# A change to a kernel

A Trainium2 kernel in Tile. Each change is traced through the code before it is run; then its result is given, and at the end why.

## The inputs

From the reference program:

~~~python
kernel_name = 'mk_hybrid_d1_jaxref_r4_4eb8dd'
~~~

The reference program's inputs, by name, type and shape:

~~~text
L0_attn_a_x: float32 [4, 1024, 256]
L0_attn_a_Wq: float32 [256, 256]
L0_attn_a_Wk: float32 [256, 256]
L0_attn_a_Wv: float32 [256, 256]
L0_attn_a_Wo: float32 [256, 256]
L0_attn_b_w_qkv: float32 [768, 256]
L0_attn_b_w_fc: float32 [256, 256]
L0_attn_b_b_fc: float32 [256]
L0_attn_b_gamma: float32 [256]
L0_attn_b_beta: float32 [256]
L0_ffn_norm_scale: float32 [256]
L0_ffn_gate_w: float32 [256, 8]
L0_ffn_gate_b: float32 [8]
L0_ffn_mlp1_w: float32 [8, 256, 1024]
L0_ffn_mlp1_b: float32 [8, 1024]
L0_ffn_mlp2_w: float32 [8, 512, 256]
L0_ffn_mlp2_b: float32 [8, 256]
~~~

## The kernel

This version passes the check below. Parts that the changes do not touch are left out, as marked.

~~~python
from bisect import bisect_right
from contextlib import ExitStack
import concourse.bass as bass
import concourse.tile as tile
from concourse import mybir
from concourse.masks import make_identity
from concourse._compat import with_exitstack
F32 = mybir.dt.float32
F32R = mybir.dt.float32r
BF16 = mybir.dt.bfloat16
I32 = mybir.dt.int32
AF = mybir.ActivationFunctionType
# ... lines 13 to 15 left out
PSUM = bass.MemoryType.PSUM
# ... lines 17 to 21 left out
KC = 2
E = 8
I = 512
NI = I // P
RB = 2
BLK = RB * P
META = 5
ROW = D + META
BATCH_REGS = 4
class Lanes:
    def __init__(self):
        self.lanes = {}
    def add(self, lane, gen, parts, slots):
        self.lanes.setdefault(lane, []).append([gen, parts / slots, 0.0])
    def slot(self):
        for tasks in list(self.lanes.values()):
            if tasks:
                tasks[0][2] += tasks[0][1]
                while tasks and tasks[0][2] > 0.0:
                    parts = next(tasks[0][0], "end")
                    if parts == "end":
                        tasks.pop(0)
                    else:
                        tasks[0][2] -= parts or 1
    def finish(self, lane):
# ... lines 47 to 56 stand in the diff
    def __init__(self, *pools):
        self.pools, self.n = pools, 0
    def tile(self, *a, **k):
        self.n += 1
        return self.pools[self.n % len(self.pools)].tile(*a, **k)
class Net:
    ROUTE_PARTS = 60
    EARLY, EARLY_TILES = 12, {"1": 7, "2": 6}
    def __init__(self, ctx, tc, T, args):
        self.tc, self.nc, self.args = tc, tc.nc, args
        self.T = T
        self.NTT = T // 512
        self.CAP = T
        self.NBLK = 2 * T // BLK + E - 1
        self.USUAL = 2 * T // BLK + E // 2
        nc = tc.nc
        self.const = const = ctx.enter_context(tc.tile_pool(name="const", bufs=1))
        self.dram = ctx.enter_context(tc.tile_pool(name="dram", bufs=1, space=DRAM))
        ident = self.ident = const.tile([P, P], F32, tag="ident", name="ident")
        make_identity(nc, ident)
        self.neghalf = const.tile([P, 8], F32, tag="neghalf", name="neghalf")
        nc.gpsimd.memset(self.neghalf, -0.5)
    def moe_setup(self, early):
        nc, const, dram, T = self.nc, self.const, self.dram, self.T
        a = self.args
# ... lines 82 to 99 left out
        self.place = const.tile([P, E], F32, tag="place", name="place")
        nc.vector.tensor_scalar(self.place, self.region, -float(E * (self.CAP + BLK)), None, ALU.add)
        self.dest = const.tile([P, T // P], I32, tag="dest", name="dest")
        nc.gpsimd.iota(self.dest, pattern=[[P, T // P]], base=0, channel_multiplier=1)
# ... lines 104 to 120 left out
        nc.gpsimd.iota(pad[:, :, D : D + 1].bitcast(I32), pattern=[[0, RB], [0, 1]], base=T, channel_multiplier=1)
        nc.scalar.dma_start(out=self.pads.rearrange("(p j) c -> p j c", j=RB), in_=pad)
        self.slots = {}
        self.acc = {"1": dram.tile([T, D], F32, tag="acc1", name="acc1"), "2": a["out"].rearrange("b s d -> (b s) d")}
# ... lines 125 to 152 left out
        for at in range(len(pieces) + 1):
# ... lines 154 to 168 left out
    def route(self, r, tt, xt, pool, ps, ps_tag, alone=False, later=None):
        nc = self.nc
        nm = f"{r}_{tt}"
        NS = 4
        def small(tag, shape, dt=F32, **k):
            return pool.tile([P] + shape, dt, tag=f"r_{tag}", name=f"{tag}_{nm}", **k)
        st, mv = small("st", [NS, 6]), small("mv", [NS, 2])
# ... lines 176 to 181 left out
        vv, rs = small("vv", [2, NS]), small("rs", [2, NS])
# ... lines 183 to 190 left out
        rp, nmr = small("rp", [NS]), small("nmr", [2, NS])
        nc.vector.tensor_scalar(rp, rs[:, 0, :], 1.0, None, ALU.add)
# ... lines 193 to 195 left out
        pay = small("pay", [NS, ROW])
        uT = small("uT", [KC, NS * P])
# ... lines 198 to 203 left out
        def number():
            nc.vector.tensor_copy(
                pay[:, :, D : D + 1].bitcast(I32), self.dest[:, tt * NS : (tt + 1) * NS].unsqueeze(2)
            )
        def residual():
            for i in range(NS):
                nc.scalar.activation(
                    xt[:, i, :], xt[:, i, :], AF.Identity, bias=nmr[:, 0, i : i + 1], scale=rp[:, i : i + 1]
                )
                yield
            t0 = tt * NS * P
# ... lines 215 to 217 left out
            if tt >= self.EARLY_TILES[r]:
# ... lines 219 to 225 left out
        if alone:
            pg = ps.tile([P, NS, E], F32, tag=ps_tag, name=f"pg_{nm}")
            for i in range(NS):
                normalised(i, (nc.vector, nc.scalar)[i % 2])
            for i in range(NS):
                pt = ps.tile([P, KC, P], F32, tag=ps_tag, name=f"ptu_{nm}_{i}")
# ... lines 232 to 236 left out
        else:
# ... lines 238 to 241 left out
            yield from residual()
            for kc in range(KC):
                pt = ps.tile([P, NS, P], F32, tag=ps_tag, name=f"ptu_{nm}_{kc}")
# ... lines 245 to 250 left out
            pg = ps.tile([P, NS, E], F32, tag=ps_tag, name=f"pg_{nm}")
# ... lines 252 to 256 left out
        lg = small("lg", [NS, E])
        nc.vector.tensor_tensor(lg, pg, self.gb.unsqueeze(1).to_broadcast([P, NS, E]), ALU.add)
        yield
        hot = small("hot", [2, NS, E])
        top = []
        for k in range(2):
            m, c, oh = small(f"m{k}", [NS, 1]), small(f"c{k}", [NS, 1]), small(f"oh{k}", [NS, E])
# ... lines 264 to 275 left out
            if k == 0:
                rest = small("rest", [NS, E])
# ... lines 278 to 280 left out
        both = small("both", [NS + 1, E], BF16)
        nc.vector.memset(both[:, NS, :], 0.0)
        nc.vector.tensor_tensor(both[:, :NS, :], hot[:, 0, :, :], hot[:, 1, :, :], ALU.add)
        if alone:
            yield from residual()
        dm, ex = small("dm", [NS, 1]), small("ex", [NS, 1])
# ... lines 287 to 290 left out
        den = small("den", [NS, 1])
        nc.vector.tensor_scalar(den, ex, 1.0, None, ALU.add)
        yield
        pr = ps.tile([P, NS + 1, E], F32, tag=ps_tag, name=f"pr_{nm}")
# ... lines 295 to 301 left out
        at = small("at", [NS, E])
        nc.vector.tensor_tensor(at, pr[:, :NS, :], self.base.unsqueeze(1).to_broadcast([P, NS, E]), ALU.add)
        base = small("base", [E], bufs=2)
        nc.vector.tensor_tensor(base, pr[:, NS, :], self.base, ALU.add)
        self.base = base
        yield
        nc.vector.tensor_tensor(pay[:, :, D + 4 : D + 5], pay[:, :, D + 3 : D + 4], ex, ALU.mult)
        nc.vector.tensor_tensor(hot, hot, at.unsqueeze(1).to_broadcast([P, 2, NS, E]), ALU.mult)
        yield
        rowf, row = small("rowf", [2, NS]), small("row", [2, NS], I32)
        nc.vector.tensor_reduce(out=rowf, in_=hot, axis=AX.X, op=ALU.add)
        yield
        nc.vector.tensor_copy(row, rowf)
        yield 2
        def send():
            for k in range(2):
                for i in range(NS):
                    s = nc.gpsimd.indirect_dma_start(
                        out=self.slots[r], out_offset=bass.IndirectOffsetOnAxis(ap=row[:, k, i : i + 1], axis=0),
                        in_=pay[:, i, :], in_offset=None,
                    )
                    self.tc.declare_no_dep(s.ins, group=f"sl{r}", reason="each token has rows of its own")
                    self.tc.add_to_no_dep_group(f"sl{r}", s.ins)
                    if tt >= self.EARLY_TILES[r]:
                        self.tc.add_to_no_dep_group(f"late{r}", s.ins)
# ... lines 327 to 332 stand in the diff
            yield from send()
    def blocks(self, r, small, ps, ps_tag, nb, key, start, lo, hi):
        nc = self.nc
        tabi, tabe = self.tables[r]
        mat, end, first, has, tab = (
            small("mat", [E, E]), small("end", [E]), small("first", [E]), small("has", [E]), small("tab", [2])
        )
        nc.vector.tensor_tensor(
            mat, key.unsqueeze(1).to_broadcast([P, E, E]), key.unsqueeze(2).to_broadcast([P, E, E]), ALU.is_ge
# ... lines 342 to 362 stand in the diff
        nc.vector.tensor_tensor(tabi[:, 2, at:hi], tabe[0:1, at:hi], tabe[0:1, at - 2 : hi - 2], ALU.not_equal)
        return end, first
    def early_table(self, r, pool, ps, ps_tag):
        nc = self.nc
        tabi = self.tables[r][0]
        def small(tag, shape, dt=F32):
            return pool.tile([P] + shape, dt, tag=f"t_{tag}", name=f"te_{tag}_{r}")
        nb, nbi, key = small("nb", [E]), small("nbi", [E], I32), small("key", [E])
        nc.vector.tensor_tensor(nbi, self.base, self.region, ALU.subtract)
        nc.vector.tensor_scalar(nbi, nbi, BLK.bit_length() - 1, None, ALU.logical_shift_right)
# ... lines 373 to 379 stand in the diff
        self.gone = gone = small("gone", [E])
        nc.vector.tensor_scalar(first, first, float(self.EARLY), None, ALU.min)
        nc.vector.scalar_tensor_tensor(gone, end, float(self.EARLY), first, ALU.min, ALU.subtract)
        self.key = key = small("late_key", [E])
        nc.vector.tensor_scalar(key, end, float(self.EARLY), 16.0, ALU.is_ge, ALU.mult)
        nc.vector.tensor_tensor(key, key, gone, ALU.mult)
        nc.vector.tensor_tensor(key, key, self.rank, ALU.add)
        nc.vector.tensor_scalar(gone, gone, float(BLK), None, ALU.mult)
        yield
    def table(self, r, pool, ps, ps_tag):
        nc = self.nc
        tabi = self.tables[r][0]
        def small(tag, shape, dt=F32):
            return pool.tile([P] + shape, dt, tag=f"t_{tag}", name=f"t_{tag}_{r}")
        endi = small("endi", [E], I32)
        nc.vector.tensor_copy(endi, self.base)
        regs = nc.values_load_multi_w_load_instructions(
            endi[0:1, :], engines=[ET.SP], min_val=0, max_val=E * (self.CAP + BLK) - BLK,
            skip_runtime_bounds_check_because="an expert's region has a block more than it can be given",
        )[1]
        for e in range(E):
            s = nc.sync.dma_start(out=self.slots[r][bass.ds(regs[e], BLK), :], in_=self.pads)
# ... lines 402 to 414 stand in the diff
    def expert_weights(self, ctx):
        n = len(self.w1)
        pool = ctx.enter_context(self.tc.tile_pool(name=f"w{n}", bufs=1, side="right"))
        self.w1.append(pool.tile([P, 2, KC, 2 * I], F32R, tag="w1", name=f"w1_{n}"))
        self.w2.append(pool.tile([P, 2, NI, D], F32R, tag="w2", name=f"w2_{n}"))
    def first_weights(self, r):
        n = len(self.w1)
        tabi = self.tables[r][0]
        regs = self.nc.values_load_multi_w_load_instructions(
            tabi[0:1, 0, 0:n], engines=[ET.SP], min_val=0, max_val=E - 1,
            skip_runtime_bounds_check_because="the table is made with this bound",
        )[1]
        for i in range(n):
            for layer in range(2):
                self.load_weights(i, layer, bass.ds(regs[i], 1))
        self.nc.vector.memset(tabi[:, 2, 0:n], 0)
    def load_weights(self, n, layer, e):
        into, src = ((self.w1, self.w1s), (self.w2, self.w2s))[layer]
        self.nc.sync.dma_start(
            out=into[n].rearrange("p h k n -> p (h k n)").bitcast(F32),
            in_=src[e].rearrange("a p h k n -> p (a h k n)").bitcast(F32),
        )
    def experts(self, ctx, r, side):
        nc, tc = self.nc, self.tc
        tabi, tabe = self.tables[r]
        p2 = ctx.enter_context(tc.tile_pool(name=f"e{r}_2", bufs=2))
        p4 = ctx.enter_context(tc.tile_pool(name=f"e{r}_4", bufs=4))
        ps_h = ctx.enter_context(tc.tile_pool(name=f"e{r}_ph", bufs=3, space=PSUM))
        ps_t = ctx.enter_context(tc.tile_pool(name=f"e{r}_pt", bufs=2, space=PSUM))
        ps_y = ctx.enter_context(tc.tile_pool(name=f"e{r}_py", bufs=1, space=PSUM))
        NH = NI // 2
        st = [dict() for _ in range(self.NBLK)]
        regs = {}
        def load_regs(i, name, row, engines, hi):
            if i % BATCH_REGS == 0:
                n = min(BATCH_REGS, self.NBLK - i)
                regs[name] = nc.values_load_multi_w_load_instructions(
                    tabi[0:1, row, i : i + n], engines=engines, min_val=0, max_val=hi,
# ... lines 453 to 460 stand in the diff
                out=s["x"], in_=self.slots[r][bass.ds(row, BLK), :].rearrange("(p j) c -> p j c", j=RB)
            )
            if i < self.EARLY:
                tc.declare_no_dep(d.ins, group=f"late{r}", reason="rows of the tiles before")
        def load_w(i, layer):
            e = load_regs(i, f"e_sp{layer}", 0, [ET.SP], E - 1)
            new = load_regs(i, f"new{layer}", 2, [ET.SP], E - 1)
            with tc.If(new > 0):
                self.load_weights(i % 2, layer, bass.ds(e, 1))
            if layer:
                b2 = st[i]["b2"] = p4.tile([P, D], F32, tag="b2", name=f"b2_{r}_{i}")
                nc.sync.dma_start(
                    out=b2, in_=self.args["b2"][bass.ds(e, 1)].rearrange("a d -> (a d)").partition_broadcast(P)
                )
        def transpose_x(i):
            s = st[i]
            pt = s["pt"] = ps_t.tile([P, KC, BLK], F32, tag="xT", name=f"pxT_{r}_{i}")
            for kc in range(KC):
                for j in range(RB):
                    nc.tensor.transpose(
                        pt[:, kc, j * P : (j + 1) * P], s["x"][:, j, kc * P : (kc + 1) * P], self.ident
                    )
        def split_x(i):
            s = st[i]
            pt = s["pt"]
            xT = s["xT"] = p2.tile([P, 2, KC, BLK], F32R, tag="xT", name=f"xT_{r}_{i}")
            for kc in range(KC):
                nc.scalar.activation(xT[:, 0, kc], pt[:, kc], AF.Copy, scale=self.ns[:, kc : kc + 1])
            for kc in range(KC):
                nc.vector.scalar_tensor_tensor(
                    xT[:, 1, kc], pt[:, kc], self.ns[:, kc : kc + 1], xT[:, 0, kc].bitcast(F32),
                    ALU.mult, ALU.subtract,
                )
            e_dve = load_regs(i, "e_dve", 0, [ET.DVE], E - 1)
            s["b1"] = p2.tile([P, 2, NI], F32, tag="b1", name=f"b1_{r}_{i}")
            nc.vector.tensor_copy(s["b1"], self.b1[:, bass.ds(e_dve, 1)].rearrange("p a g n -> p (a g) n"))
        def row_weights(i):
            s = st[i]
            w = s["w"] = p4.tile([P, RB, 2], F32, tag="w", name=f"w_{r}_{i}")
            nc.gpsimd.tensor_scalar(w, s["x"][:, :, D + 1 : D + 3], tabe[:, i : i + 1], None, ALU.is_equal)
            nc.gpsimd.tensor_tensor(w, w, s["x"][:, :, D + 3 : D + 5], ALU.mult)
            nc.gpsimd.tensor_tensor(w[:, :, 0:1], w[:, :, 0:1], w[:, :, 1:2], ALU.add)
        def layer1(i, hf, g):
            s = st[i]
            w1 = self.w1[i % 2]
            ph = s["ph", hf, g] = ps_h.tile([P, NH, BLK], F32, tag="h", name=f"ph_{r}_{i}_{hf}{g}")
            for n in range(NH):
                c = g * I + (hf * NH + n) * P
                todo = [(hw, hx, kc) for hw, hx in ((0, 0), (1, 0), (0, 1)) for kc in range(KC)]
                for m, (hw, hx, kc) in enumerate(todo):
                    nc.tensor.matmul(
# ... lines 512 to 517 stand in the diff
                s["gl", hf] = p2.tile([P, 2, NH, BLK], F32, tag="gl", name=f"gl_{r}_{i}_{hf}")
            gl, ph = s["gl", hf], s["ph", hf, g]
            for n in range(NH):
                b1 = s["b1"][:, g, hf * NH + n : hf * NH + n + 1]
                if g == 0:
                    nc.vector.tensor_scalar(gl[:, g, n, :], ph[:, n, :], b1, 7.0, ALU.add, ALU.min)
                else:
                    nc.vector.tensor_scalar(gl[:, g, n, :], ph[:, n, :], b1, -6.0, ALU.add, ALU.max)
        def gate(i, hf):
            s = st[i]
            gl = s["gl", hf]
            sig = s["sig", hf] = p2.tile([P, NH, BLK], F32, tag="sig", name=f"sig_{r}_{i}_{hf}")
            nc.scalar.activation(sig, gl[:, 0], AF.Sigmoid, scale=1.702)
            nc.gpsimd.tensor_tensor(sig, gl[:, 0], sig, ALU.mult)
        def hidden(i, hf):
            s = st[i]
            gl = s["gl", hf]
            nc.vector.scalar_tensor_tensor(gl[:, 1], gl[:, 1], 8.0, s["sig", hf], ALU.min, ALU.mult)
        def split_h(i, hf):
            s = st[i]
            gl = s["gl", hf]
            hT = s["hT", hf] = p2.tile([P, 2, NH, BLK], F32R, tag=f"hT{hf}", name=f"hT_{r}_{i}_{hf}")
            nc.scalar.copy(hT[:, 0], gl[:, 1])
            nc.vector.tensor_tensor(hT[:, 1], gl[:, 1], hT[:, 0].bitcast(F32), ALU.subtract)
        def layer2(i):
            s = st[i]
            py = s["py"] = ps_y.tile([P, RB, D], F32, tag="y", name=f"py_{r}_{i}")
            for j in range(RB):
                for hf in range(2):
                    todo = [(hx, hw, n) for hx, hw in ((0, 0), (0, 1), (1, 0)) for n in range(NH)]
                    for m, (hx, hw, n) in enumerate(todo):
                        nc.tensor.matmul(
                            py[:, j], s["hT", hf][:, hx, n, j * P : (j + 1) * P],
# ... lines 551 to 556 stand in the diff
            nc.vector.tensor_tensor(y, s["py"], s["b2"].unsqueeze(1).to_broadcast([P, RB, D]), ALU.add)
        def scale(i):
            s = st[i]
            for j in range(RB):
                nc.scalar.mul(s["y"][:, j], s["y"][:, j], s["w"][:, j, 0:1])
        def store(i):
            s = st[i]
            for j in range(RB):
                d = nc.gpsimd.indirect_dma_start(
                    out=self.acc[r],
                    out_offset=bass.IndirectOffsetOnAxis(ap=s["x"][:, j, D : D + 1].bitcast(I32), axis=0),
                    in_=s["y"][:, j], in_offset=None, compute_op=ALU.add, bounds_check=self.T - 1, oob_is_err=False,
                )
                tc.declare_no_dep(d.ins, group=f"y{r}_{i}", reason="different rows of one block")
                tc.add_to_no_dep_group(f"y{r}_{i}", d.ins)
                if i < self.EARLY:
# ... lines 573 to 582 stand in the diff
                if i == lo + 2:
                    for j in range(lo, lo + 2):
                        load_w(j, 0)
                        load_w(j, 1)
            for s in range(lo - 2, hi + 2):
                if lo + AHEAD <= s + AHEAD < hi:
                    load(s + AHEAD)
                up, now, prev = lo <= s + 2 < hi, lo <= s + 1 < hi, lo <= s < hi
                if up:
                    transpose_x(s + 2)
                if lo <= s - 1 < hi:
                    weigh(s - 1)
                if up:
# ... lines 596 to 602 stand in the diff
                    scale(s - 1)
                    store(s - 1)
                if prev:
                    hidden(s, 1)
                if now:
                    layer1(s + 1, 0, 1)
                    bias(s + 1, 0, 1)
                if prev:
                    split_h(s, 1)
                if now:
                    layer1(s + 1, 1, 0)
                    bias(s + 1, 1, 0)
                    gate(s + 1, 1)
                    hidden(s + 1, 0)
                    layer1(s + 1, 1, 1)
                    bias(s + 1, 1, 1)
                    split_h(s + 1, 0)
                    row_weights(s + 1)
                    if s + 3 < hi:
# ... lines 622 to 628 stand in the diff
        with tc.manual_schedule(engines={ET.PE, ET.DVE, ET.Activation}):
            go(0, USUAL)
            n_all = nc.values_load_multi_w_load_instructions(
                tabi[0:1, 0, self.NBLK : self.NBLK + 1], engines=list(mybir.ALL_ENGINES), min_val=0,
                max_val=self.NBLK, skip_runtime_bounds_check_because="no more blocks can be needed",
# ... lines 634 to 640 stand in the diff
        NH, NT = S // TB, S // P
        main = ExitStack()
        def pool(name, bufs, ctx=main, **k):
            return ctx.enter_context(tc.tile_pool(name=name, bufs=bufs, **k))
        kept = pool("a_k", 2, ctx)
        ps_k = pool("a_ps_k", 2, ctx, space=PSUM)
        wp = pool("a_w", 1)
        p2 = pool("a_2", 2)
        pe = pool("a_es", 14)
        ps_s = pool("a_ps_s", 3, space=PSUM)
        ps_x = Banks(ps_k, pool("a_ps_x", 2, space=PSUM))
        ps_v = pool("a_ps_v", 1, space=PSUM)
        xs, res = {}, {}
        def load_x(into, tag, b, h):
            into[b, h] = (first if into is xs else kept).tile([P, NS, D], F32, tag=tag, bufs=2, name=f"{tag}_{b}_{h}")
            nc.sync.dma_start(
                out=into[b, h], in_=a["x"][b, h * TB : (h + 1) * TB, :].rearrange("(n p) d -> p n d", p=P)
            )
        w, raw = {}, {}
        def load_w(name):
            w[name] = (kept if name == "wo" else first).tile([P, 2, KC, D], F32R, tag=name, bufs=1, name=f"{name}_sb")
            raw[name] = pe.tile([P, KC, D], F32, tag="es", name=f"{name}_raw")
            nc.scalar.dma_start(out=raw[name], in_=a[name])
        def split_w(name):
            nc.scalar.copy(w[name][:, 0], raw[name])
# ... lines 666 to 749 left out
        def turn(b, h, how):
            xn = xs.pop((b, h))
# ... lines 752 to 759 left out
        def project(b, h, j, mc, how):
# ... lines 761 to 764 left out
            yield from passes(
                pp, lambda l, kc: w[name][:, l, kc, mc * P : (mc + 1) * P], lambda r, kc: xT[:, r, kc, :], 2
            )
            sg = first.tile([P, 2, TB], F32R, tag="sg", bufs=2, name=f"sg_{nm}")
# ... lines 769 to 776 left out
        def prepare(b):
            for h in range(NH):
                yield from norm(b, h)
            yield
            yield
            for h in range(NH):
                yield from turn(b, h, "")
                if b + 1 < B:
                    load_x(xs, "x", b + 1, h)
                for j in range(2):
                    for mc in range(2):
                        yield from project(b, h, j, mc, "")
        def prepare_v(b, h):
            xT = xTs.pop((b, h))
            nm = f"a{b}_{h}"
            for i2 in range(NS // 2):
                pv = ps_x.tile([P, 2, D], F32, tag="x", name=f"pv_{nm}_{i2}")
                for i in range(2):
                    t = 2 * i2 + i
                    yield from passes(
# ... lines 797 to 804 left out
        held = {}
# ... lines 806 to 831 left out
        MAXIMA = (11, 27)
        def fits(u, b, g, half):
            n = b * NG + g
            return held.get(("q", u % Q_SLOTS)) == u and all(
                held.get(("k", n % K_SLOTS, h)) == n for h in range(half + 1)
# ... lines 837 to 841 left out
        def maxima(u, b, g, half):
            q, k = slots(u, b, g, half)
            mx = p2.tile([P, NS, 2, 2], F32, tag="mx", name=f"mx_{u}")
            if half:
                first = p2.tile([P, NS, 2, 2], F32, tag="first", name=f"first_{u}")
            left = MAXIMA[half]
            for q4 in range(NS):
# ... lines 849 to 851 left out
                for par in range(2):
                    for hh in range(2):
                        if half:
                            pm = ps_x.tile([P, TB], F32, tag="x", name=f"pm_{u}_{q4}_{par}{hh}_0")
                            nc.tensor.matmul(pm, q[:, 2 * par + hh, qs], k[:, hh, 0:TB], start=True, stop=True)
                            nc.vector.tensor_reduce(
                                out=first[:, q4, par, hh : hh + 1], in_=pm, axis=AX.X, op=ALU.max
                            )
                            left -= 1
# ... lines 861 to 869 left out
                        if at == pack - 1:
# ... lines 871 to 879 left out
                            left -= 1
                            if left:
                                yield
            if half:
                nc.vector.tensor_tensor(mx, mx, first, ALU.max)
# ... lines 885 to 911 left out
        def scores(u, b, g, half, kb, j):
# ... lines 913 to 928 left out
            if at == pack - 1:
                last = nc.scalar.activation(es, sc, AF.Exp)
                if diag:
                    last = nc.gpsimd.affine_select(
# ... lines 933 to 935 left out
                es_by.setdefault((u, kb), []).append(last.ins.name)
            return es[:, at, :]
        def values(u, b, g, half, kb, es):
# ... lines 939 to 952 left out
            if kb == nkb - 1:
                oT = p2.tile([P, TB], F32, tag="oT", name=f"oT_{u}")
                nc.scalar.copy(oT, avs.pop(u))
                after.append(lambda: normalise(u, b, g, half, oT))
        def normalise(u, b, g, half, oT):
# ... lines 958 to 971 left out
            if g == NG - 1:
                side.add("finish", finish(b, half), 17, FIN if (b, half) == (B - 1, 0) else 40)
        def finish(b, half):
            nm = f"o{b}_{half}"
            ps = ps_x if b < B - 1 else ps_k
            for _ in range(4):
                yield
            oT = kept.tile([P, 2, KC, TB], F32R, tag="xT", name=f"oT2_{nm}")
            for kc in range(KC):
                pt = ps.tile([P, NS, P], F32, tag="x", name=f"pt_{nm}_{kc}")
                for i in range(NS):
                    nc.tensor.transpose(
                        pt[:, i, :], o_tok[b, half][:, i, kc * P : (kc + 1) * P], self.ident
                    )
                split(oT[:, :, kc, :], pt.rearrange("p n t -> p (n t)"), f"{nm}_{kc}", "fast" if b == B - 1 else "")
                yield
            for _ in range(2):
                yield
            for i2 in range(NS // 2):
                py = ps.tile([P, 2, D], F32, tag="x", name=f"py_{nm}_{i2}")
                for i in range(2):
                    t = 2 * i2 + i
                    yield from passes(
                        py[:, i, :], lambda l, kc: oT[:, l, kc, t * P : (t + 1) * P],
                        lambda r, kc: w["wo"][:, r, kc, :], 3,
                    )
                x2 = res[b, half][:, 2 * i2 : 2 * i2 + 2, :]
                nc.vector.tensor_tensor(x2, py, x2, ALU.add)
            side.add(
                "route", done(b, half, res.pop((b, half)), ps, send_late if (b, half) == (B - 1, NH - 1) else send), self.ROUTE_PARTS - 8, RTE if (b, half) == (B - 1, 0) else ROUTE
            )
            yield
        def send(gen):
            side.add("send", gen, 8, 24)
        def send_late(gen):
            side.add("late", gen, 1, 10**9)
# ... lines 1008 to 1013 left out
        side = Lanes()
        LEAD = 40
        after = []
# ... lines 1017 to 1027 left out
        def ahead(n):
            nonlocal made
            while made < n and loaded() and next(chunks, "end") != "end":
# ... lines 1031 to 1088 left out
        late = []
        step = 0
        with tc.manual_schedule():
            start()
        side.add("prepare", prepare_v(0, 1), 8, 8)
        for u, unit in enumerate(units):
# ... lines 1095 to 1106 left out
            for kb in range(NS * (half + 1)):
                at = step % STEPS
# ... lines 1109 to 1111 left out
                if at == (2 if b else 10) and b + 1 < B:
                    zero_rows(b + 1, nc.gpsimd)
                    side.add("prepare", prepare(b + 1), NH * (NORM + 14) + 2, HPG * (SLOT_AT - at) - 2)
                if at == SLOT_AT and b + 1 < B:
                    side.finish("prepare")
                    load_k(NG * (b + 1))
                    load_q(UB * (b + 1))
                    for h in range(NH):
                        side.add("prepare", prepare_v(b + 1, h), 8, HPG * (STEPS - SLOT_AT) // NH - 1)
                if at == SLOT_AT and b == 0:
                    side.add("background", *background())
                if at == 0 and b:
                    side.finish("prepare")
                if at == 0 and b == B - 1:
                    side.finish("background")
                    freed()
                now, after[:] = after[:], []
                es = []
                for j in range(HPG):
                    es.append(scores(u, *unit, kb, j))
                    if j % 2:
                        t = step + j / HPG
                        ahead(min(int(sum(MAXIMA) * t / (3 * NS)) + LEAD, 7 * t + 14))
                    side.slot()
                for f in now:
                    f()
                late.append((u, *unit, kb, es))
                if len(late) > 2:
                    values(*late.pop(0))
                step += 1
        while late:
            values(*late.pop(0))
# ... lines 1144 to 1154 stand in the diff
        NH = S // TB
        def pool(ctx, name, bufs, **k):
            return ctx.enter_context(tc.tile_pool(name=name, bufs=bufs, **k))
        wp = pool(tail, "b_w", 1)
        px = pool(tail, "b_x", 8)
        pt1 = pool(tail, "b_t", 2)
        ph = pool(head, "b_h", 2, side="right")
        ps_k = pool(tail, "b_ps_k", 2, space=PSUM)
        main = ExitStack()
        ps_s = pool(main, "b_ps_s", 2, space=PSUM)
        ps_x = Banks(ps_k, pool(main, "b_ps_x", 2, space=PSUM))
        m = ph.tile([P, 2, KC, D], F32R, tag="m", bufs=1, name="b_m")
        w2 = ph.tile([P, KC, D], F32, tag="w2", bufs=1, name="b_w2")
        vecs = {}
        def weights():
            qkv = ph.tile([P, 3 * KC, D], F32, tag="xT", name="b_qkv")
            nc.sync.dma_start(out=qkv, in_=a["wqkv"])
            fc = ph.tile([P, KC, D], F32, tag="qT", bufs=3, name="b_fc_w")
            nc.sync.dma_start(out=fc, in_=a["wfc"])
            for name in ("b_fc", "gamma", "beta"):
                vecs[name] = wp.tile([P, D], F32, tag=name, name=f"{name}_sb")
                nc.sync.dma_start(out=vecs[name], in_=a[name].partition_broadcast(P))
            for n, (l, r) in enumerate(((qkv[:, 0:KC], qkv[:, KC : 2 * KC]), (qkv[:, 2 * KC :], fc))):
                pw = ps_x.tile([P, KC, D], F32, tag="x", name=f"pw_{n}")
                for dc in range(KC):
# ... lines 1180 to 1214 left out
        def scaled(dst, src, nm):
            rs, nmr = norms.pop(nm)
# ... lines 1217 to 1224 left out
        def load(b, h):
            x = xs[b, h] = px.tile([P, NS, D], F32, tag="x", name=f"b_x_{b}_{h}")
            source(b, h, x)
        def norm(b, h):
            xb = xbs[b, h] = px.tile([P, NS, D], F32, tag="xb", bufs=5, name=f"xb_{b}_{h}")
            yield from scaled(xb, xs[b, h], f"x{b}_{h}")
# ... lines 1231 to 1268 left out
        def prepare(b):
            yield from norm(b, 0)
            yield from stats(xs[b, 1], f"x{b}_1")
            yield from turn(b, 0)
            yield from norm(b, 1)
            yield 1.5
            yield from project(b, 0)
            yield from turn(b, 1)
# ... lines 1277 to 1280 left out
            yield from project(b, 1)
            yield from values(b)
            if b + 1 < B:
                yield from stats(xs[b + 1, 0], f"x{b + 1}_0")
        PREPARE = 30
        exps = []
        def scores(b, h):
            den = pt1.tile([P, NS], F32, tag="den", name=f"den_{b}_{h}")
            for i in range(NS):
                sc = ps_s.tile([P, S], F32, tag="s", name=f"sc_{b}_{h}_{i}")
                nmax = pt1.tile([P, 1], F32, tag="nmax", bufs=4, name=f"nmax_{b}_{h}_{i}")
                for kh in range(NH):
# ... lines 1293 to 1295 left out
                    )):
                        if kh == 0 and n == 0:
                            numerators()
# ... lines 1299 to 1302 left out
            def total():
                numerators()
# ... lines 1305 to 1308 left out
                yield from finish(b, h, rsum)
            side.add("finish", total(), 16, SLOTS)
        def numerators():
            while exps:
                sc, nmax, den = exps.pop(0)
                nc.scalar.activation(sc, sc, AF.Exp, bias=nmax, accum_out=den)
        def finish(b, h, rsum):
            x, xb = xs.pop((b, h)), xbs.pop((b, h))
            for i in range(NS):
                nc.vector.scalar_tensor_tensor(
                    xb[:, i, :], zs[b], rsum[:, i : i + 1], xb[:, i, :], ALU.mult, ALU.add
                )
                yield 0.5
            yield from stats(xb, f"h{b}_{h}")
            yield from scaled(xb, xb, f"h{b}_{h}")
            nc.vector.tensor_tensor(xb, xb, bcast(vecs["gamma"]), ALU.mult)
            yield 3
            nc.vector.tensor_tensor(x, x, xb, ALU.add)
            yield 1
            side.add("route", done(b, h, x, ps_x if b < B - 1 else ps_k, send if b < B - 1 else send_late), ROUTE, SLOTS - (4 if b == B - 2 else 0))
        def send(gen):
            side.add("send", gen, 8, SLOTS)
        def send_late(gen):
            side.add("late", gen, 1, 10**9)
        ROUTE = self.ROUTE_PARTS - 8
        side = Lanes()
        SLOTS = 4 * NS
        for h in range(NH):
            load(0, h)
        for _ in stats(xs[0, 0], "x0_0"):
            pass
        weights()
        for _ in prepare(0):
            pass
        for b in range(B):
            if b + 1 < B:
                side.add("prepare", prepare(b + 1), PREPARE, NH * SLOTS)
            for h in range(NH):
                for _ in scores(b, h):
                    side.slot()
# ... lines 1349 to 1357 stand in the diff
    ctx: ExitStack, tc, x, wq, wk, wv, wo, wqkv, wfc, b_fc, gamma, beta, norm_scale, gate_w, gate_b, w1, b1, w2, b2, out
):
    nc = tc.nc
    B, S, _ = x.shape
    TB = 512
    NH = S // TB
    net = Net(
        ctx, tc, B * S,
        dict(
            x=x, wq=wq, wk=wk, wv=wv, wo=wo, wqkv=wqkv, wfc=wfc, b_fc=b_fc, gamma=gamma, beta=beta,
            norm_scale=norm_scale, gate_w=gate_w, gate_b=gate_b, w1=w1, b1=b1, w2=w2, b2=b2, out=out,
        ),
    )
    net.tables = {
        r: (
            net.const.tile([1, 3, net.NBLK + 1], I32, tag=f"tabi{r}", name=f"tabi_{r}"),
            net.const.tile([P, net.NBLK], F32, tag=f"tabe{r}", name=f"tabe_{r}"),
        )
        for r in "12"
    }
    def rows(t, b, h):
        t0 = b * S + h * TB
        return t[t0 : t0 + TB].rearrange("(n p) d -> p n d", p=P)
    with ExitStack() as c:
        first = ExitStack()
        fp = first.enter_context(tc.tile_pool(name="a_first", bufs=1, side="right"))
        net.moe_setup(fp)
        rp = c.enter_context(tc.tile_pool(name="rt1", bufs=1))
        net.route_start("1", rp)
        def freed():
            first.close()
            net.expert_weights(ctx)
        side = net.attention_a(
# ... lines 1391 to 1397 stand in the diff
            net.experts(e, "1", side)
    head = ExitStack()
    with ExitStack() as c:
        rp = c.enter_context(tc.tile_pool(name="rt2", bufs=2))
        net.route_start("2", rp)
# ... lines 1403 to 1409 stand in the diff
def _laid_out(inputs):
    import numpy as np
    a = {k.removeprefix("L0_"): np.asarray(v) for k, v in inputs.items()}
    def chunked(w):
        return w.reshape(-1, P, w.shape[1]).transpose(1, 0, 2)
    E, D, F = a["ffn_mlp1_w"].shape
    NI = F // 2 // P
    w1 = a["ffn_mlp1_w"].reshape(E, D // P, P, F // 2, 2).transpose(0, 2, 1, 4, 3).reshape(E, P, D // P, F)
    b1 = a["ffn_mlp1_b"].reshape(E, NI, P, 2).transpose(2, 0, 3, 1)
    w2 = a["ffn_mlp2_w"].reshape(E, NI, P, D).transpose(0, 2, 1, 3)
    laid = {
        "x": a["attn_a_x"],
        "wq": chunked(a["attn_a_Wq"].T),
        "wk": chunked(a["attn_a_Wk"].T),
        "wv": chunked(a["attn_a_Wv"].T),
        "wo": chunked(a["attn_a_Wo"].T),
        "wqkv": chunked(a["attn_b_w_qkv"]),
        "wfc": chunked(a["attn_b_w_fc"].T),
        "b_fc": a["attn_b_b_fc"],
        "gamma": a["attn_b_gamma"],
        "beta": a["attn_b_beta"],
        "norm_scale": a["ffn_norm_scale"].reshape(-1, P).T,
        "gate_w": chunked(a["ffn_gate_w"]),
        "gate_b": a["ffn_gate_b"],
        "w1": w1,
# ... lines 1435 to 1438 left out
    return {k: np.ascontiguousarray(v) for k, v in laid.items()}
def kernel(**inputs):
    import concourse.bacc as _bacc
    from concourse.bass_utils import run_bass_kernel_spmd as _run
    nc = _bacc.Bacc("TRN2", target_bir_lowering=False, num_devices=1)
    arrays, args = {}, []
    for name, a in _laid_out(inputs).items():
# ... lines 1446 to 1457 left out
~~~

## The check

Each version is built for the chip and then run in the instruction-level simulator with its race detector on. The run must end, and the outputs must be finite and agree with the reference within bounds. A version can fail by a data race, a semaphore race, a deadlock, NaN or inf, wrong values, a read of memory that it has not written, or a refusal by the build. The simulator fills memory that was never written with NaN and refuses most reads of bytes that still belong to an earlier tile. Tile gives a tile its slot at its first write; tiles of one tag take their slots in the order in which the code first writes them, while other ready work may be reordered; a deadlock over slots is found when the kernel is built.

## Change 1, to the kernel above

~~~diff
--- before.py
+++ after.py
@@ -47,10 +47,11 @@
         for gen, _, _ in self.lanes.pop(lane, []):
             for _ in gen:
                 pass
-    def step(self, lane):
-        tasks = self.lanes.get(lane)
-        while tasks and next(tasks[0][0], "end") == "end":
-            tasks.pop(0)
+    def each(self, *lanes):
+        for lane in lanes:
+            tasks = self.lanes.get(lane)
+            while tasks and next(tasks[0][0], "end") == "end":
+                tasks.pop(0)
     def busy(self, *lanes):
         return any(self.lanes.get(lane) for lane in lanes)
 class Banks:
@@ -327,6 +328,8 @@
                     yield
         if tt == self.EARLY_TILES[r] - 1:
             yield from self.early_table(r, pool, ps, ps_tag)
+        if tt == self.T // 512 - 1:
+            yield from self.table(r, pool, ps, ps_tag)
         if later:
             later(send())
         else:
@@ -342,21 +345,26 @@
         )
         nc.vector.tensor_tensor(mat, mat, nb.unsqueeze(1).to_broadcast([P, E, E]), ALU.mult)
         nc.vector.tensor_reduce(out=end, in_=mat, axis=AX.X, op=ALU.add)
+        yield
         nc.vector.tensor_tensor(first, end, nb, ALU.subtract)
         nc.vector.tensor_scalar(mat[:, 0], end, self.blk, None, ALU.is_le)
         nc.vector.scalar_tensor_tensor(has, first, self.blk, mat[:, 0], ALU.is_le, ALU.subtract)
+        yield
         nc.vector.tensor_tensor(mat[:, 0], has, self.rank, ALU.mult)
         nc.vector.scalar_tensor_tensor(mat[:, 1], first, -float(BLK), start, ALU.mult, ALU.add)
         nc.vector.tensor_tensor(mat[:, 1], mat[:, 1], has, ALU.mult)
+        yield
         nc.vector.tensor_reduce(out=tab, in_=mat[:, 0:2], axis=AX.X, op=ALU.add)
         nc.vector.scalar_tensor_tensor(tab[:, 1:2], self.blk, float(BLK), tab[:, 1:2], ALU.mult, ALU.add)
         pads = float(E * (self.CAP + BLK))
         nc.vector.tensor_scalar(tab[:, 1:2], tab[:, 1:2], pads, pads, ALU.add, ALU.min)
+        yield
         pe = ps.tile([P, P], F32, tag=ps_tag, name=f"pe_tab_{r}{lo}")
         nc.tensor.matmul(pe, tab[:, 0:1].to_broadcast([P, P]), self.ident, start=True, stop=True)
         nc.vector.tensor_scalar(tabe[:, lo:hi], pe[:, : hi - lo], 1.0, None, ALU.max)
         pt = ps.tile([1, P], F32, tag=ps_tag, name=f"pt_tab_{r}{lo}")
         nc.tensor.matmul(pt, tab[:, 1:2], self.ident, start=True, stop=True)
+        yield
         nc.vector.tensor_copy(tabi[:, 1, lo:hi], pt[:, : hi - lo])
         nc.vector.tensor_scalar(tabi[:, 0, lo:hi], tabe[0:1, lo:hi], -1.0, float(E), ALU.mult, ALU.add)
         at = max(lo, 2)
@@ -373,7 +381,7 @@
         nc.vector.tensor_copy(nb, nbi)
         yield
         nc.vector.scalar_tensor_tensor(key, nb, float(E), self.rank, ALU.mult, ALU.add)
-        end, first = self.blocks(r, small, ps, ps_tag, nb, key, self.place, 0, self.EARLY)
+        end, first = yield from self.blocks(r, small, ps, ps_tag, nb, key, self.place, 0, self.EARLY)
         nc.vector.memset(tabi[:, 2, 0:2], 1)
         self.first_weights(r)
         yield
@@ -402,13 +410,16 @@
             self.tc.declare_no_dep(s.ins, group=f"sl{r}", reason="rows that no token has")
             for group in ("sl", "late"):
                 self.tc.add_to_no_dep_group(f"{group}{r}", s.ins)
+        yield
         nb, nbi, start = small("nb", [E]), small("nbi", [E], I32), small("start", [E])
         nc.vector.tensor_tensor(start, self.region, self.gone, ALU.add)
         nc.vector.scalar_tensor_tensor(nbi, self.base, float(BLK - 1), start, ALU.add, ALU.subtract)
+        yield
         nc.vector.tensor_scalar(nbi, nbi, BLK.bit_length() - 1, None, ALU.logical_shift_right)
         nc.vector.tensor_copy(nb, nbi)
         nc.vector.tensor_tensor(start, self.place, self.gone, ALU.add)
-        self.blocks(r, small, ps, ps_tag, nb, self.key, start, self.EARLY, self.NBLK)
+        yield
+        yield from self.blocks(r, small, ps, ps_tag, nb, self.key, start, self.EARLY, self.NBLK)
         n_all = small("n_all", [1])
         nc.vector.tensor_reduce(out=n_all, in_=nb, axis=AX.X, op=ALU.add)
         nc.vector.tensor_scalar(tabi[:, 0, self.NBLK : self.NBLK + 1], n_all[0:1], float(self.EARLY), None, ALU.add)
@@ -453,8 +464,17 @@
                     skip_runtime_bounds_check_because="the table is made with this bound",
                 )[1]
             return regs[name][i % BATCH_REGS]
+        count = 0
+        def beside():
+            nonlocal count
+            count += 1
+            side.each("finish", "route", *(["late"] if count % 3 == 0 else []))
         def load(i):
             s = st[i]
+            if i == self.EARLY:
+                print("left", {k: len(v) for k, v in side.lanes.items()}, count)
+                for lane in ("finish", "route", "late"):
+                    side.finish(lane)
             row = load_regs(i, "row", 1, [ET.SP], E * (self.CAP + BLK))
             s["x"] = p4.tile([P, RB, ROW], F32, tag="x", bufs=8, name=f"x_{r}_{i}")
             d = nc.sync.dma_start(
@@ -512,6 +532,7 @@
                         ph[:, n, :], w1[:, hw, kc, c : c + P], s["xT"][:, hx, kc, :],
                         start=(m == 0), stop=(m == len(todo) - 1),
                     )
+                beside()
         def bias(i, hf, g):
             s = st[i]
             if g == 0:
@@ -551,6 +572,7 @@
                             self.w2[i % 2][:, hw, hf * NH + n, :],
                             start=(hf == 0 and m == 0), stop=(hf == 1 and m == len(todo) - 1),
                         )
+                    beside()
         def weigh(i):
             s = st[i]
             y = s["y"] = p4.tile([P, RB, D], F32, tag="y", bufs=3, name=f"y_{r}_{i}")
@@ -573,10 +595,6 @@
                     tc.declare_no_dep(d.ins, group=f"late_acc{r}", reason="tokens of the tiles before")
             st[i] = None
         AHEAD = 5
-        sends = 8 * (self.T // 512 - self.EARLY_TILES[r])
-        def send(s):
-            if s >= self.EARLY - AHEAD - sends // 2:
-                side.step("late")
         def go(lo, hi):
             for i in range(lo, min(lo + AHEAD, hi)):
                 load(i)
@@ -596,7 +614,6 @@
                     split_x(s + 2)
                 if now:
                     layer1(s + 1, 0, 0)
-                    send(s)
                     bias(s + 1, 0, 0)
                     gate(s + 1, 0)
                 if lo <= s - 1 < hi:
@@ -622,7 +639,6 @@
                         load_w(s + 3, 0)
                 if prev:
                     layer2(s)
-                    send(s)
                     if s + 2 < hi:
                         load_w(s + 2, 1)
         USUAL = self.USUAL
@@ -634,7 +650,7 @@
             )[1][0]
             with tc.If(n_all > USUAL):
                 go(USUAL, self.NBLK)
-    def attention_a(self, ctx, first, done, background, freed, last):
+    def attention_a(self, ctx, first, done, background, freed):
         nc, tc, a = self.nc, self.tc, self.args
         B, S, H, DK = 4, 1024, 16, 16
         HPG, NG, TB, NS = 4, 4, 512, 4
@@ -1144,11 +1160,9 @@
         while after:
             flush()
         main.close()
-        for lane in ("finish", "route", "send"):
-            side.finish(lane)
-        last(ps_k)
+        side.finish("send")
         return side
-    def attention_b(self, head, tail, source, done, last):
+    def attention_b(self, head, tail, source, done):
         nc, tc, a = self.nc, self.tc, self.args
         B, S = 4, 1024
         TB, NS = 512, 4
@@ -1349,9 +1363,7 @@
             side.finish("prepare")
         head.close()
         main.close()
-        for lane in ("finish", "route", "send"):
-            side.finish(lane)
-        last(ps_k)
+        side.finish("send")
         return side
 @with_exitstack
 def hybrid_block_kernel(
@@ -1391,7 +1403,6 @@
             c, fp,
             lambda b, h, t, ps, later: net.route("1", b * NH + h, t, rp, ps, "x", (b, h) == (B - 1, NH - 1), later),
             lambda: (net.moe_prep(fp), net.PREP_PARTS, 4 * 96), freed,
-            lambda ps: net.table("1", rp, ps, "x"),
         )
         net.expert_weights(ctx)
         with ExitStack() as e:
@@ -1403,7 +1414,6 @@
         side = net.attention_b(
             head, c, lambda b, h, t: nc.sync.dma_start(out=t, in_=rows(net.acc["1"], b, h)),
             lambda b, h, t, ps, later: net.route("2", b * NH + h, t, rp, ps, "x", (b, h) == (B - 1, NH - 1), later),
-            lambda ps: net.table("2", rp, ps, "x"),
         )
         with ExitStack() as e:
             net.experts(e, "2", side)
~~~

### Trace

1. The diff, in order.
   - `Lanes.step` becomes `each(*lanes)`: one part of each named lane per call.
   - `route` runs `self.table` when `tt == 7` (T = 4096). It uses tags `t_*` and PSUM tag `x`.
   - `blocks` gains five yields and becomes a generator. `early_table` and `table` use `yield from`.
   - `experts` gains `beside()` after each `layer1` and after each `j` of `layer2`. At `load(12)` there is a print, and the lanes are finished.
   - The old `send(s)` calls go.
   - `attention_a` and `attention_b` lose `last` and now finish only lane `send`. Work in `finish` and `route` survives into `experts`.

2. Generator plumbing. `end, first = yield from self.blocks(...)` receives `return end, first`. In `table`, the yields sit inside a generator driven by `yield from self.table(...)`. `each` tests `tasks` before `next`, and an absent lane gives None, which ends the loop. When the last `finish` task ends, `next` returns "end" and the task is popped, and the next task is then advanced. Nothing is lost here.

3. Is the table complete before the blocks past 12 read it? `load_regs` reads batches of four, so i = 8..11 is the last early batch. `load(12)` finishes `finish`, `route` and `late` in that order before `load_regs(12, "row", ...)`. A finish task adds its route, and the route adds its send, so the order covers the chain. `load_w(12, ...)` is traced later still. The `n_all` read follows `go(0, USUAL)` with USUAL = 32 + 4 = 36, after that point. `tabe[:, i]` for i < 12 is written by the early table.

4. Is the early table complete before `load(0)`? For r = "2" it belongs to tt = 5, which is (b, h) = (2, 1). Its finish lane is paced at 16 parts over 16 slots during scores(3, 0). Its route is paced at 52 parts over 12 slots during scores(3, 1), leaving four slots of slack, about 17 parts, for five new yields. For r = "1" it belongs to tt = 6, (3, 0), and the constants FIN and RTE are in left-out lines. If that route did not end, its `send` task would be queued after `side.finish("send")` and `each` never names `send`. This stays open and cannot be settled from the print.

5. PSUM space. `ps_k` keeps 2 banks. `ps_h` has 3 tiles of [128, 2, 256] F32 = 2048 B, so 3 banks. `ps_t` has 2 and `ps_y` has 1. The total is 8, as before the change, so it fits exactly. That fit also means the six expert banks are precisely the ones `main` gave up in `attention_b`: `ps_s` with 2 tiles of [128, 1024] F32 = 4096 B = 4 banks, and the closed half of `ps_x` with 2.

6. Does surviving work touch tiles of the closed pools in attention A? The `after` list is flushed before `main.close()`. `finish(3, half)` takes `ps_k`, `kept` tiles and `w["wo"]`, which is in `kept`. `o_tok` is allocated in left-out lines, so its pool is not shown. `res` tiles come from `kept` through `load_x`. The printed operands stay alive, because `c` is open around `net.experts`.

7. The same question for attention B. In `scores`, `numerators()` runs when `kh == 0 and n == 0` of the next `sc`, so each exponential is delayed by one tile. Tiles i = 0, 1, 2 of (3, 1) are handled by the matmuls of i = 1, 2, 3. Tile i = 3 has no successor. The append itself is left out, but `total()` opens with `numerators()`, which empties `exps` through `nc.scalar.activation(sc, sc, AF.Exp, bias=nmax, accum_out=den)`. `sc` comes from `ps_s`, a pool of `main`.

8. When does that `total()` first run? `side.add("finish", total(), 16, SLOTS)` is the end of the `scores` generator, so after the last `side.slot()` of (3, 1) nothing advances it. Next come `side.finish("prepare")`, `head.close()`, `main.close()` and `side.finish("send")`. Lane `send` does not hold it. The removed loop did run it here, before any new PSUM pool was opened. Now it is first advanced by `beside()` in `experts`.

9. Expert trace for r = "2". s = -2 gives `transpose_x(0)` and `split_x(0)`. s = -1 gives `transpose_x(1)`, `split_x(1)`, `layer1(0, 0, 0)`, and only then the first `beside()`. The `Exp` on the last `sc` therefore comes on ScalarE behind the `AF.Copy` activations of `split_x(0)` and `split_x(1)`. The expert body is under `tc.manual_schedule` for PE, DVE and Activation, so it is not moved ahead.

10. Which bank? 4 batches x 2 halves x 4 give 32 `sc` tiles, so the last one has the second slot of `ps_s`. If the banks are laid in pool order, that is banks 2 and 3 of the six. `ps_h` then takes 0 to 2, `ps_t` 3 and 4, `ps_y` 5. The first `ps_t` tile, written by `transpose_x(0)`, lies on bank 3. Another layout changes only which expert tile is hit, since all six banks are reused.

11. Follow the waits. `transpose_x(0)` needs the last `sc` released. The release depends on all accessors of `sc`, including the late `Exp`. The `Exp` is behind `split_x(0)` on ScalarE, which the Trainium skill (TensorE: Matmul & The Clock Gate) gives as strict FIFO. `split_x(0)` reads the tile that `transpose_x(0)` writes. The circle closes. If instead the release were taken at the close, the `Exp` would read and overwrite a bank holding expert data, so correct results would not follow that way either.

12. Remaining places. Early accumulating stores are grouped `late_acc` against late residual rows, and touch other tokens. From block 12 on, the residuals have been traced before the store. The pad DMAs keep both no-dep groups. The alone route holds `pg` beside `ptu` tiles in `ps_k`, but its own finish has ended by then. No further fault is visible.

13. Weighing. The missing flush of the last delayed `Exp` in attention B is met on every schedule, provided the left-out lines append each `sc`, which the head of `total()` implies. Slot waits forming a cycle are found at the build, ahead of any simulated read of reused bank bytes. The unsettled pace of tile 6 in attention A ranks below. The forecast is a deadlock, with a read of another tile's bytes as the alternative.

Verdict before the run: it deadlocks (chance of passing: 20 in 100).

### Result

The version deadlocked.

~~~text
DeadlockException: Deadlock detected!
Tile w_2_4_18828 (needed by I-18829, InstTensorScalarPtr from kernel.py::520) is waiting for a slot of tag 'w' of pool 'e2_4' (bufs=4); all of that tag's slots are held by w_2_0_18092, w_2_1_18222, w_2_2_18389, w_2_3_18593.
If the tiles on a line above must be live at the same time, raise bufs= for their tag or give some of them another tag.
  line 1464, in kernel: with tile.TileContext(nc, schedule_with_timeline_sim=True) as tc:
~~~

## Trying a fix

Steps 7 to 11 found it. ScalarE halts at `split_x(0)`, so no `scale` frees `w_2_0` to `w_2_3`, and `w_2_4` starves in pool `e2_4` (bufs=4). More slots would not help; the last `Exp` must be traced before `main.close()`, leaving the remaining finish work deferred.

~~~diff
--- before.py
+++ after.py
@@ -1362,4 +1362,5 @@
                     side.slot()
             side.finish("prepare")
+        numerators()
         head.close()
         main.close()
~~~

The extra `numerators()` empties `exps` while `ps_s` is open, so the last `sc` is released without any expert instruction, and the later call in `total()` finds an empty list. No tile or bank is added. Two risks stay: the unprinted pool of `zs`, which the deferred finish still reads, and the unsettled pace of tile 6 in step 4. Both weigh less than the closed circle. Chance of passing: 71 in 100.

The patched version passed the check.

The run confirms that one earlier `numerators()` cures the deadlock; it does not prove the halt at `split_x(0)`, which rests on step 10's assumed layout, and no chip run was made. The try's "must be traced before `main.close()`" is too strict: the removed loop ran after that close, before the expert pools opened. Given up is only the deferral of this `Exp` into the expert work.

## Why change 1 failed

The last use of a PSUM tile must precede, in a fixed engine order, work that depends on the next tile in its bank. The rule comes from Tile's order of overlapping tiles and from `manual_schedule`. Before the change, the loop over `finish`, `route` and `send` traced the delayed `Exp` after `main.close()` but ahead of every expert instruction, which protected these lines.

On a chip. The build stops while the instructions are being ordered, so no program exists and nothing reaches a chip.

The trace in hindsight. The forecast was right. Steps 7, 8 and 11 decided it. Steps 1 and 9 place `beside()` wrongly: by its indentation it runs after each `n` of `layer1` and after each `hf` of `layer2`, so the first call comes inside `layer1(0, 0, 0)`. It still comes behind `split_x(0)` and `split_x(1)`, so the forecast is not touched.

The counts hold: 32 `sc` tiles, 4 + 2 banks freed, six taken, USUAL = 36. Step 7 inferred the append to `exps`, whose line is left out; the pass of the patched version bears it out. Step 10's bank numbers assume a layout that nothing printed confirms, and step 11 builds on them. The last sentence of step 10 goes too far: the circle needs a tile of `ps_t` that waits for the last `sc`, because neither `split_x(0)` nor `split_x(1)` waits for a tile of `ps_h` or `ps_y`.

The trace did not foresee the reported symptom, tag `w` running out on Pool, which is outside the manual engines and ran ahead. The doubt of step 4 about tile 6 in attention A stands unchanged in the patched version, which passes, so it does no harm there.

To carry over. When a flush of deferred work is moved in among work that reuses the banks of a closed PSUM pool, list what each deferred generator still reads from that pool. Check that no instruction fixed ahead of such a read on its engine depends on a new tile in the same banks. A slot message on another tag may name only the engine that ran ahead.
